# A change to a kernel

A Trainium2 kernel in raw Bass. Each change is traced through the code before it is run; then its result is given, and at the end why.

## The inputs

From the reference program:

~~~python
kernel_name = 'mk_flamingo_gated_d1_seqx_r8_bb7a4f'
~~~

The reference program's inputs, by name, type and shape:

~~~text
x: float32 [16, 128, 256]
ctx_2048: float32 [16, 128, 256]
g_xattn: float32 [1]
g_ffn: float32 [1]
L0_xattn_time_decay: float32 [256]
L0_xattn_time_first: float32 [256]
L0_ffn_gate_w: float32 [16, 256]
L0_ffn_w_gate: float32 [16, 176, 256]
L0_ffn_w_up: float32 [16, 176, 256]
L0_ffn_w_down: float32 [16, 256, 176]
~~~

## The kernel

This version passes the check below.

~~~python
from contextlib import ExitStack
import concourse.bass as bass
from concourse import mybir
F32 = mybir.dt.float32
F32R = mybir.dt.float32r
ALU = mybir.AluOpType
ACT = mybir.ActivationFunctionType
AX = mybir.AxisListType
P = 128
SEQS, STEPS, CH = 16, 128, 256
EXPERTS, FEAT, TOPK = 16, 176, 6
CC = CH // P
TOKENS = SEQS * STEPS
MAIN = 384
TOK = 512
BLOCKS = (TOKENS - TOK) // MAIN + 1
TILES = EXPERTS * FEAT // P
WCOLS = 3 * CH
STAGE = 4
PAD = EXPERTS + 2
EPS = 1e-5
EARLY = 9
EARLY_LN = 5
W_FIRST = 11
RECIPS = 4
def owners(j):
    f0, f1 = j * P, (j + 1) * P
    return [(e, max(f0, e * FEAT) - f0, min(f1, (e + 1) * FEAT) - f0) for e in range(f0 // FEAT, (f1 - 1) // FEAT + 1)]
class Signal:
    def __init__(self, sem, per):
        self.sem, self.per = sem, per
    def at(self, b, k=None):
        return b * self.per + (self.per if k is None else k)
def first(b):
    return isinstance(b, int) and b == 0
def width(b):
    return TOK if isinstance(b, int) and b == BLOCKS - 1 else MAIN
def program(nc, x_tok, x_chan, v_chan, w_all, gate_w, decay_u, gates, out):
    cw_rows = nc.dram_tensor("cw_rows", (BLOCKS, EXPERTS, TOK), F32, kind="Internal").ap()
    with ExitStack() as ctx:
        def sb(name, shape, dt=F32):
            return ctx.enter_context(nc.sbuf_tensor(name, shape, dt))
        def signal(name, per=1):
            return Signal(ctx.enter_context(nc.semaphore(name)), per)
        w_hi = sb("w_hi", [P, TILES, WCOLS], F32R)
        w_lo = sb("w_lo", [P, TILES, WCOLS], F32R)
        w_raw = sb("w_raw", [P, STAGE, WCOLS])
        xk = sb("xk", [P, TOK // STEPS, CH])
        v_a = sb("v_a", [P, CC * TOK])
        x_x1 = sb("x_x1", [P, CC * TOK])
        e1_h = sb("e1_h", [P, CC * TOK])
        b_h = sb("b_h", [P, CC * TOK])
        e2_den = sb("e2_den", [P, CC * TOK])
        num_y = sb("num_y", [P, CC * TOK])
        decay = sb("decay", [P, CC * TOK])
        x1 = sb("x1", [P, CC * TOK])
        h_hi = sb("h_hi", [P, CC, TOK], F32R)
        h_lo = sb("h_lo", [P, CC, TOK], F32R)
        cw_b = sb("cw_b", [P, 2, TOK])
        a32 = sb("a32", [P, 2, TOK])
        a_hi = sb("a_hi", [P, 2, TOK], F32R)
        a_lo = sb("a_lo", [P, 2, TOK], F32R)
        ident = sb("ident", [P, P])
        gw = sb("gw", [P, CC, EXPERTS])
        params = sb("params", [P, 2, CC])
        g_raw = sb("g_raw", [P, 2])
        g_tanh = sb("g_tanh", [P, 2])
        decay_col = sb("decay_col", [P, 2, CC])
        u_min = sb("u_min", [P, CC])
        u_max = sb("u_max", [P, CC])
        c1 = sb("c1", [P, CC])
        minus_half = sb("minus_half", [P, TOK // STEPS])
        carrier = sb("carrier", [P, 1])
        v0 = sb("v0", [P, CC * TOK // STEPS])
        bn = sb("bn", [P, TOK // STEPS, 6])
        mv = sb("mv", [P, TOK // STEPS, 2])
        var_eps = sb("var_eps", [P, TOK // STEPS])
        rs = sb("rs", [P, TOK // STEPS])
        lmax = sb("lmax", [P, TOK // STEPS])
        lsub = sb("lsub", [P, TOK // STEPS, EXPERTS])
        ex = sb("ex", [P, TOK // STEPS, PAD])
        esum = sb("esum", [P, TOK // STEPS])
        rsum = sb("rsum", [P, TOK // STEPS])
        top = sb("top", [P, TOK // STEPS, 8])
        rest = sb("rest", [P, TOK // STEPS, PAD])
        cw = sb("cw", [P, TOK // STEPS, EXPERTS])
        def chan(buf, b):
            return buf[:, 0:CC * width(b)].rearrange("p (c t) -> p c t", c=CC)
        def seqs(buf, b):
            return buf[:, 0:CC * width(b)].rearrange("p (s t) -> p s t", t=STEPS)
        def flat(buf, b):
            return buf[:, 0:CC * width(b)]
        def tokm(buf, b):
            return buf[:, 0:CC * width(b)].rearrange("p (n c) -> p n c", c=CH)
        ps_gate = ctx.enter_context(nc.psum_tensor("ps_gate", [P, 2, TOK], F32))
        ps_up = ctx.enter_context(nc.psum_tensor("ps_up", [P, 2, TOK], F32))
        ps_y = ctx.enter_context(nc.psum_tensor("ps_y", [P, CC, TOK], F32))
        ps_mix = ctx.enter_context(nc.psum_tensor("ps_mix", [P, CC, TOK], F32))
        ps_tok = ps_mix[:, :, :].rearrange("p c (n k) -> p (c n) k", k=CH)
        params_in = signal("params_in")
        w_in = [signal(f"w_in{i}") for i in range(STAGE)]
        w_hi_ready, w_lo_ready = signal("w_hi_ready"), signal("w_lo_ready")
        ident_zero, ident_ready, half_ready = signal("ident_zero"), signal("ident_ready"), signal("half_ready")
        dve_const, act_const, decay_exp, u_ready = (signal("dve_const"), signal("act_const"),
                                                    signal("decay_exp"), signal("u_ready"))
        xk_in, v_in, x_in = signal("xk_in", 16), signal("v_in", 16), signal("x_in", 16)
        k_bn, k_mv, k_eps, k_rs, k_norm = (signal("k_bn"), signal("k_mv"), signal("k_eps"),
                                          signal("k_rs"), signal("k_norm"))
        k_turned, e1_ready, e2_ready = signal("k_turned"), signal("e1_ready"), signal("e2_ready")
        ev_ready, ev2_ready, v0_kept = signal("ev_ready"), signal("ev2_ready"), signal("v0_kept")
        sum_a, sum_b, num_ready, den_ready = (signal("sum_a"), signal("sum_b"), signal("num_ready"),
                                              signal("den_ready"))
        rden_ready, y_ready, y0_ready, x1_new = (signal("rden_ready"), signal("y_ready"), signal("y0_ready"),
                                                 signal("x1_new"))
        x1_turned, h_bn, h_mv, h_eps, h_rs, h_norm = (signal("x1_turned"), signal("h_bn"), signal("h_mv"),
                                                     signal("h_eps"), signal("h_rs"), signal("h_norm"))
        h_turned, h_ready, logits_ready = signal("h_turned"), signal("h_ready"), signal("logits_ready")
        lmax_ready, lsub_ready, ex_ready = signal("lmax_ready"), signal("lsub_ready"), signal("ex_ready")
        esum_ready, rsum_ready, top_ready, top_cut = (signal("esum_ready"), signal("rsum_ready"),
                                                      signal("top_ready"), signal("top_cut"))
        rest_ready, cw_raw, cw_ready = signal("rest_ready"), signal("cw_raw"), signal("cw_ready")
        cw_turned, cw_copied, cw_stored = signal("cw_turned"), signal("cw_copied"), signal("cw_stored", 16)
        h_hi_ready, h_lo_ready, x1_kept = signal("h_hi_ready", CC), signal("h_lo_ready", CC), signal("x1_kept")
        gate_done, up_done, down_done = signal("gate_done", TILES), signal("up_done", TILES), signal("down_done", TILES)
        silu_ready, gu_ready, act_ready = signal("silu_ready", TILES), signal("gu_ready", TILES), signal("act_ready", TILES)
        a_hi_ready, a_lo_ready = signal("a_hi_ready", TILES), signal("a_lo_ready", TILES)
        cw_in = [signal(f"cw_in{i}", 16 * sum(len(owners(j)) for j in range(i, TILES, 2))) for i in range(2)]
        out_ready, stored = signal("out_ready"), signal("stored", 16)
        def cw_arrived(b, j):
            return cw_in[j % 2].at(b, 16 * sum(len(owners(i)) for i in range(j % 2, j + 1, 2)))
        block = ctx.enter_context(nc.Block())
        @block.sync
        def _(sp):
            def load_w(j):
                if j >= STAGE:
                    sp.wait_ge(w_lo_ready.sem, j - STAGE + 1)
                sp.dma_start(w_raw[:, j % STAGE, :], w_all[j]).then_inc(w_in[j % STAGE].sem, 16)
            def store_cw(b):
                sp.wait_ge(cw_copied.sem, cw_copied.at(b))
                sp.dma_start(cw_rows[bass.ds(b, 1), :, 0:width(b)].rearrange("a e t -> (a e) t"),
                             e2_den[0:EXPERTS, 0:width(b)]).then_inc(cw_stored.sem, 16)
            def spread_cw(b, j):
                n = b * TILES + j
                if j == 0:
                    sp.wait_ge(cw_stored.sem, cw_stored.at(b))
                if not (first(b) and j < 2):
                    sp.wait_ge(act_ready.sem, n - 1)
                for e, p0, p1 in owners(j):
                    row = cw_rows[bass.ds(b, 1), e, 0:width(b)]
                    sp.dma_start(cw_b[p0:p1, j % 2, 0:width(b)],
                                 row.broadcast_to([p1 - p0, width(b)])).then_inc(cw_in[j % 2].sem, 16)
            def store_result(b):
                sp.wait_ge(out_ready.sem, out_ready.at(b))
                sp.dma_start(out[:, :, bass.ds(b * MAIN, width(b))], chan(x1, b)).then_inc(stored.sem, 16)
            def tiles(b):
                for j in range(2, TILES):
                    spread_cw(b, j)
                    if first(b) and j - 2 + EARLY + STAGE < TILES:
                        load_w(j - 2 + EARLY + STAGE)
            def through(b):
                tiles(b)
                store_cw(b + 1)
                spread_cw(b + 1, 0)
                spread_cw(b + 1, 1)
                store_result(b)
            sp.dma_start(params[:, :, :], decay_u).then_inc(params_in.sem, 16)
            sp.dma_start(gw[:, :, :], gate_w).then_inc(params_in.sem, 16)
            sp.dma_start(g_raw[:, 0:1], gates[0:1].partition_broadcast(P)).then_inc(params_in.sem, 16)
            sp.dma_start(g_raw[:, 1:2], gates[1:2].partition_broadcast(P)).then_inc(params_in.sem, 16)
            for j in range(W_FIRST):
                load_w(j)
            store_cw(0)
            spread_cw(0, 0)
            spread_cw(0, 1)
            for j in range(W_FIRST, EARLY + STAGE):
                load_w(j)
            through(0)
            with sp.Fori(1, BLOCKS - 2) as b:
                through(b)
            through(BLOCKS - 2)
            tiles(BLOCKS - 1)
            store_result(BLOCKS - 1)
            sp.wait_ge(stored.sem, stored.at(BLOCKS - 1))
        @block.tensor
        def _(pe):
            def product(dst, pairs, start, stop):
                for i, ((s_hi, s_lo), (m_hi, m_lo)) in enumerate(pairs):
                    nc.tensor.matmul(dst, s_hi, m_hi, start=start and i == 0, stop=False)
                    nc.tensor.matmul(dst, s_hi, m_lo, start=False, stop=False)
                    last = nc.tensor.matmul(dst, s_lo, m_hi, start=False, stop=stop and i == len(pairs) - 1)
                return last
            def weights(j, part, c):
                cols = slice(part * CH + c * P, part * CH + (c + 1) * P)
                return w_hi[:, j, cols], w_lo[:, j, cols]
            def turn_k(b):
                pe.wait_ge(k_norm.sem, k_norm.at(b))
                if not first(b):
                    pe.wait_ge(cw_copied.sem, cw_copied.at(b - 1))
                for c in range(CC):
                    for n in range(width(b) // P):
                        mm = nc.tensor.transpose(ps_mix[:, c, n * P:(n + 1) * P], xk[:, n, c * P:(c + 1) * P],
                                                 ident[:, :])
                mm.then_inc(k_turned.sem, 1)
            def turn_x1(b):
                pe.wait_ge(x1_new.sem, x1_new.at(b))
                pe.wait_ge(e2_ready.sem, e2_ready.at(b))
                for n in range(width(b) // P):
                    for c in range(CC):
                        mm = nc.tensor.transpose(ps_tok[:, n, c * P:(c + 1) * P],
                                                 chan(x_x1, b)[:, c, n * P:(n + 1) * P], ident[:, :])
                mm.then_inc(x1_turned.sem, 1)
            def turn_h(b):
                pe.wait_ge(h_norm.sem, h_norm.at(b))
                for c in range(CC):
                    for n in range(width(b) // P):
                        mm = nc.tensor.transpose(ps_mix[:, c, n * P:(n + 1) * P],
                                                 tokm(e1_h, b)[:, n, c * P:(c + 1) * P], ident[:, :])
                mm.then_inc(h_turned.sem, 1)
            def logits(b):
                pe.wait_ge(h_ready.sem, h_ready.at(b))
                for n in range(width(b) // P):
                    for c in range(CC):
                        mm = nc.tensor.matmul(ps_mix[:, 1, n * EXPERTS:(n + 1) * EXPERTS],
                                              chan(b_h, b)[:, c, n * P:(n + 1) * P], gw[:, c, :],
                                              start=(c == 0), stop=(c == CC - 1))
                mm.then_inc(logits_ready.sem, 1)
            def turn_cw(b):
                pe.wait_ge(cw_ready.sem, cw_ready.at(b))
                for n in range(width(b) // P):
                    mm = nc.tensor.transpose(ps_mix[0:EXPERTS, 0, n * P:(n + 1) * P], cw[:, n, :], ident[:, :])
                mm.then_inc(cw_turned.sem, 1)
            def mix(b, slot):
                if slot == 4:
                    turn_k(b)
                if slot == 14:
                    turn_x1(b)
                if slot == 17:
                    turn_h(b)
                if slot == 18:
                    logits(b)
                if slot == 20:
                    turn_cw(b)
            def gate_up(b, j):
                n = b * TILES + j
                h = [(h_hi[:, c, 0:width(b)], h_lo[:, c, 0:width(b)]) for c in range(CC)]
                if first(b):
                    pe.wait_ge(w_lo_ready.sem, j + 1)
                if j == 0:
                    pe.wait_ge(h_lo_ready.sem, h_lo_ready.at(b))
                if not (first(b) and j < 2):
                    pe.wait_ge(silu_ready.sem, n - 1)
                product(ps_gate[:, j % 2, 0:width(b)], [(weights(j, 0, c), h[c]) for c in range(CC)],
                        True, True).then_inc(gate_done.sem, 1)
                if not (first(b) and j < 2):
                    pe.wait_ge(gu_ready.sem, n - 1)
                product(ps_up[:, j % 2, 0:width(b)], [(weights(j, 1, c), h[c]) for c in range(CC)],
                        True, True).then_inc(up_done.sem, 1)
            def down(b, j):
                n = b * TILES + j
                pe.wait_ge(a_lo_ready.sem, n + 1)
                if j == 0 and not first(b):
                    pe.wait_ge(out_ready.sem, out_ready.at(b - 1))
                a = (a_hi[:, j % 2, 0:width(b)], a_lo[:, j % 2, 0:width(b)])
                for c in range(CC):
                    mm = product(ps_y[:, c, 0:width(b)], [(weights(j, 2, c), a)], j == 0, j == TILES - 1)
                mm.then_inc(down_done.sem, 1)
            def tiles(b, ahead):
                for j in range(1, TILES):
                    gate_up(b, j)
                    if j >= 2:
                        down(b, j - 2)
                    if ahead:
                        mix(b + 1, j)
                down(b, TILES - 2)
            def through(b):
                tiles(b, True)
                gate_up(b + 1, 0)
                down(b, TILES - 1)
            pe.wait_ge(ident_ready.sem, 1)
            for slot in range(TILES):
                if slot == 18:
                    pe.wait_ge(params_in.sem, 64)
                if slot == 20:
                    gate_up(0, 0)
                mix(0, slot)
            through(0)
            with pe.Fori(1, BLOCKS - 2) as b:
                through(b)
            through(BLOCKS - 2)
            tiles(BLOCKS - 1, False)
            down(BLOCKS - 1, TILES - 1)
        @block.scalar
        def _(act):
            def load_xk(b):
                n = width(b) // STEPS
                act.dma_start(xk[:, 0:n, :], x_tok[:, bass.ds(b * (MAIN // STEPS), n), :]).then_inc(xk_in.sem, 16)
            def load_v(b):
                act.dma_start(chan(v_a, b), v_chan[:, :, bass.ds(b * MAIN, width(b))]).then_inc(v_in.sem, 16)
            def load_x(b):
                act.dma_start(chan(x_x1, b), x_chan[:, :, bass.ds(b * MAIN, width(b))]).then_inc(x_in.sem, 16)
            def split_w(j):
                act.wait_ge(w_in[j % STAGE].sem, 16 * (j // STAGE + 1))
                nc.scalar.copy(w_hi[:, j, :], w_raw[:, j % STAGE, :]).then_inc(w_hi_ready.sem, 1)
            def exps(b):
                act.wait_ge(k_turned.sem, k_turned.at(b))
                nc.scalar.activation(chan(e1_h, b), ps_mix[:, :, 0:width(b)], ACT.Exp).then_inc(e1_ready.sem, 1)
                if not first(b):
                    act.wait_ge(cw_stored.sem, cw_stored.at(b - 1))
                for c in range(CC):
                    last = nc.scalar.activation(chan(e2_den, b)[:, c, :], ps_mix[:, c, 0:width(b)], ACT.Exp,
                                                bias=u_min[:, c:c + 1])
                last.then_inc(e2_ready.sem, 1)
            def mix(b, slot):
                if slot == 1:
                    if not first(b):
                        act.wait_ge(x1_new.sem, x1_new.at(b - 1))
                    load_xk(b)
                    load_v(b)
                if slot == 4:
                    exps(b)
                if slot == 17:
                    act.wait_ge(h_turned.sem, h_turned.at(b))
                    nc.scalar.copy(chan(b_h, b), ps_mix[:, :, 0:width(b)]).then_inc(h_ready.sem, 1)
                if slot == 18:
                    n = width(b) // STEPS
                    act.wait_ge(lsub_ready.sem, lsub_ready.at(b))
                    nc.scalar.activation(ex[:, 0:n, 0:EXPERTS], lsub[:, 0:n, :], ACT.Exp).then_inc(ex_ready.sem, 1)
                if slot == 20:
                    act.wait_ge(cw_turned.sem, cw_turned.at(b))
                    nc.scalar.copy(e2_den[0:EXPERTS, 0:width(b)],
                                   ps_mix[0:EXPERTS, 0, 0:width(b)]).then_inc(cw_copied.sem, 1)
            def split_h(b):
                if not first(b):
                    act.wait_ge(up_done.sem, up_done.at(b - 1))
                act.wait_ge(h_ready.sem, h_ready.at(b))
                for c in range(CC):
                    nc.scalar.copy(h_hi[:, c, 0:width(b)], chan(b_h, b)[:, c, :]).then_inc(h_hi_ready.sem, 1)
            def keep_x1(b):
                if not first(b):
                    act.wait_ge(stored.sem, stored.at(b - 1))
                act.wait_ge(x1_turned.sem, x1_turned.at(b))
                nc.scalar.copy(flat(x1, b), flat(x_x1, b)).then_inc(x1_kept.sem, 1)
            def tile(b, j):
                n = b * TILES + j
                act.wait_ge(gate_done.sem, n + 1)
                if not (first(b) and j < 2):
                    act.wait_ge(a_lo_ready.sem, n - 1)
                nc.scalar.activation(a32[:, j % 2, 0:width(b)], ps_gate[:, j % 2, 0:width(b)],
                                     ACT.Silu).then_inc(silu_ready.sem, 1)
                if first(b) and j + EARLY < TILES:
                    split_w(j + EARLY)
                if j == TILES - 1 and not (isinstance(b, int) and b == BLOCKS - 1):
                    split_h(b + 1)
                act.wait_ge(act_ready.sem, n + 1)
                if not (first(b) and j < 2):
                    act.wait_ge(down_done.sem, n - 1)
                nc.scalar.copy(a_hi[:, j % 2, 0:width(b)], a32[:, j % 2, 0:width(b)]).then_inc(a_hi_ready.sem, 1)
            def tiles(b, ahead):
                for j in range(1, TILES):
                    tile(b, j)
                    if ahead:
                        mix(b + 1, j)
                    if j == 5:
                        keep_x1(b)
                        if ahead:
                            act.wait_ge(x1_kept.sem, x1_kept.at(b))
                            load_x(b + 1)
            def through(b):
                tiles(b, True)
                tile(b + 1, 0)
            mix(0, 1)
            load_x(0)
            act.wait_ge(params_in.sem, 64)
            nc.scalar.activation(g_tanh[:, :], g_raw[:, :], ACT.Tanh).then_inc(act_const.sem, 1)
            nc.scalar.activation(decay_col[:, 0, :], params[:, 0, :], ACT.Exp).then_inc(decay_exp.sem, 1)
            act.wait_ge(decay_exp.sem, 1)
            nc.scalar.activation(decay_col[:, 1, :], decay_col[:, 0, :], ACT.Exp, scale=-1.0).then_inc(act_const.sem, 1)
            act.wait_ge(u_ready.sem, 2)
            nc.scalar.activation(c1[:, :], u_max[:, :], ACT.Exp, scale=-1.0).then_inc(act_const.sem, 1)
            early = {4: range(0, 7), 17: range(7, 8), 18: range(8, EARLY)}
            for slot in range(2, TILES):
                mix(0, slot)
                if slot == 17:
                    split_h(0)
                for j in early.get(slot, ()):
                    split_w(j)
            tile(0, 0)
            through(0)
            with act.Fori(1, BLOCKS - 2) as b:
                through(b)
            through(BLOCKS - 2)
            tiles(BLOCKS - 1, False)
        @block.gpsimd
        def _(pool):
            def split_w(j):
                pool.wait_ge(w_hi_ready.sem, j + 1)
                nc.gpsimd.tensor_tensor(w_lo[:, j, :], w_raw[:, j % STAGE, :], w_hi[:, j, :].bitcast(F32),
                                        ALU.subtract).then_inc(w_lo_ready.sem, 1)
            def inverse_deviation(b, eps_done, rs_done):
                n = width(b) // STEPS
                pool.wait_ge(eps_done.sem, eps_done.at(b))
                nc.gpsimd.tensor_tensor(rs[:, 0:n], var_eps[:, 0:n], minus_half[:, 0:n], ALU.pow).then_inc(rs_done.sem, 1)
            def weigh_v_new(b):
                pool.wait_ge(v_in.sem, v_in.at(b))
                pool.wait_ge(e2_ready.sem, e2_ready.at(b))
                if not first(b):
                    pool.wait_ge(x1_new.sem, x1_new.at(b - 1))
                nc.gpsimd.tensor_tensor(flat(num_y, b), flat(e2_den, b), flat(v_a, b), ALU.mult).then_inc(ev2_ready.sem, 1)
            def weigh_v(b):
                pool.wait_ge(e1_ready.sem, e1_ready.at(b))
                pool.wait_ge(ev2_ready.sem, ev2_ready.at(b))
                pool.wait_ge(v0_kept.sem, v0_kept.at(b))
                nc.gpsimd.tensor_tensor(flat(v_a, b), flat(e1_h, b), flat(v_a, b), ALU.mult).then_inc(ev_ready.sem, 1)
            def tile(b, j):
                n = b * TILES + j
                pool.wait_ge(a_hi_ready.sem, n + 1)
                nc.gpsimd.tensor_tensor(a_lo[:, j % 2, 0:width(b)], a32[:, j % 2, 0:width(b)],
                                        a_hi[:, j % 2, 0:width(b)].bitcast(F32),
                                        ALU.subtract).then_inc(a_lo_ready.sem, 1)
                if first(b) and j + EARLY < TILES:
                    split_w(j + EARLY)
            def tiles(b, ahead):
                for j in range(1, TILES):
                    if ahead and j == 5:
                        weigh_v_new(b + 1)
                    if ahead and j == 7:
                        weigh_v(b + 1)
                    tile(b, j)
                    if ahead and j == 2:
                        inverse_deviation(b + 1, k_eps, k_rs)
                    if ahead and j == 15:
                        inverse_deviation(b + 1, h_eps, h_rs)
            def through(b):
                tiles(b, True)
                tile(b + 1, 0)
            nc.gpsimd.memset(ident[:, :], 0.0).then_inc(ident_zero.sem, 1)
            pool.wait_ge(ident_zero.sem, 1)
            nc.gpsimd.affine_select(out=ident[:, :], in_=ident[:, :], compare_op=ALU.not_equal, fill=1.0, base=0,
                                    pattern=[[-1, P]], channel_multiplier=1).then_inc(ident_ready.sem, 1)
            nc.gpsimd.memset(minus_half[:, :], -0.5).then_inc(half_ready.sem, 1)
            pool.wait_ge(half_ready.sem, 1)
            inverse_deviation(0, k_eps, k_rs)
            weigh_v_new(0)
            weigh_v(0)
            for j in range(EARLY_LN):
                split_w(j)
            inverse_deviation(0, h_eps, h_rs)
            for j in range(EARLY_LN, EARLY):
                split_w(j)
            tile(0, 0)
            through(0)
            with pool.Fori(1, BLOCKS - 2) as b:
                through(b)
            through(BLOCKS - 2)
            tiles(BLOCKS - 1, False)
        @block.vector
        def _(dve):
            def statistics(b, src, bn_done, mv_done, eps_done):
                n = width(b) // STEPS
                for i in range(n):
                    last = nc.vector.bn_stats(bn[:, i, :], src[:, i, :])
                last.then_inc(bn_done.sem, 1)
                dve.wait_ge(bn_done.sem, bn_done.at(b))
                nc.vector.memset(carrier[:, :], 0.0)
                for i in range(n):
                    last = nc.vector.bn_aggr(mv[:, i, :], bn[:, i, :])
                last.then_inc(mv_done.sem, 1)
                dve.wait_ge(mv_done.sem, mv_done.at(b))
                nc.vector.tensor_scalar(var_eps[:, 0:n], mv[:, 0:n, 1], EPS, None, ALU.add).then_inc(eps_done.sem, 1)
            def normalise(b, dst, src, rs_done, norm_done):
                n = width(b) // STEPS
                dve.wait_ge(rs_done.sem, rs_done.at(b))
                for i in range(n):
                    last = nc.vector.tensor_scalar(dst[:, i, :], src[:, i, :], mv[:, i, 0:1], rs[:, i:i + 1],
                                                   ALU.subtract, ALU.mult)
                last.then_inc(norm_done.sem, 1)
            def decayed_sums(b, dst, src, done):
                nc.vector.tensor_tensor_scan(flat(dst, b), decay[:, TOK - width(b):TOK + width(b)], flat(src, b),
                                             0.0, ALU.mult, ALU.add).then_inc(done.sem, 1)
            def add_sums(b, dst, sums, done):
                n = width(b) // STEPS
                for c in range(CC):
                    s = slice(c * n, (c + 1) * n)
                    last = nc.vector.scalar_tensor_tensor(seqs(dst, b)[:, s, 1:STEPS], seqs(sums, b)[:, s, 0:STEPS - 1],
                                                          c1[:, c:c + 1], seqs(dst, b)[:, s, 1:STEPS], ALU.mult, ALU.add)
                last.then_inc(done.sem, 1)
            def route(b):
                n = width(b) // STEPS
                dve.wait_ge(ex_ready.sem, ex_ready.at(b))
                nc.vector.tensor_reduce(esum[:, 0:n], ex[:, 0:n, 0:EXPERTS], AX.X, ALU.add).then_inc(esum_ready.sem, 1)
                for i in range(n):
                    last = nc.vector.max(top[:, i, :], ex[:, i, :])
                last.then_inc(top_ready.sem, 1)
                dve.wait_ge(top_ready.sem, top_ready.at(b))
                nc.vector.memset(top[:, 0:n, TOPK:8], -1.0).then_inc(top_cut.sem, 1)
                dve.wait_ge(top_cut.sem, top_cut.at(b))
                dve.wait_ge(esum_ready.sem, esum_ready.at(b))
                nc.vector.reciprocal(rsum[:, 0:n], esum[:, 0:n]).then_inc(rsum_ready.sem, 1)
                for i in range(n):
                    last = nc.vector.match_replace(rest[:, i, :], top[:, i, :], ex[:, i, :], 0.0)
                last.then_inc(rest_ready.sem, 1)
                dve.wait_ge(rest_ready.sem, rest_ready.at(b))
                nc.vector.tensor_tensor(cw[:, 0:n, :], ex[:, 0:n, 0:EXPERTS], rest[:, 0:n, 0:EXPERTS],
                                        ALU.subtract).then_inc(cw_raw.sem, 1)
                dve.wait_ge(cw_raw.sem, cw_raw.at(b))
                dve.wait_ge(rsum_ready.sem, rsum_ready.at(b))
                nc.vector.tensor_tensor(cw[:, 0:n, :], cw[:, 0:n, :],
                                        rsum[:, 0:n].unsqueeze(2).to_broadcast([P, n, EXPERTS]),
                                        ALU.mult).then_inc(cw_ready.sem, 1)
            def mix(b, slot):
                n = width(b) // STEPS
                if slot == 2:
                    dve.wait_ge(xk_in.sem, xk_in.at(b))
                    statistics(b, xk, k_bn, k_mv, k_eps)
                if slot == 3:
                    normalise(b, xk, xk, k_rs, k_norm)
                if slot == 5:
                    dve.wait_ge(v_in.sem, v_in.at(b))
                    nc.vector.tensor_copy(v0[:, 0:CC * n], seqs(v_a, b)[:, :, 0]).then_inc(v0_kept.sem, 1)
                    dve.wait_ge(e1_ready.sem, e1_ready.at(b))
                    decayed_sums(b, b_h, e1_h, sum_b)
                if slot == 7:
                    dve.wait_ge(sum_b.sem, sum_b.at(b))
                    dve.wait_ge(ev2_ready.sem, ev2_ready.at(b))
                    add_sums(b, e2_den, b_h, den_ready)
                if 7 <= slot < 7 + RECIPS:
                    if slot == 7:
                        dve.wait_ge(den_ready.sem, den_ready.at(b))
                    s = slice(CC * n * (slot - 7) // RECIPS, CC * n * (slot - 6) // RECIPS)
                    ins = nc.vector.reciprocal(seqs(e2_den, b)[:, s, 1:STEPS], seqs(e2_den, b)[:, s, 1:STEPS])
                    if slot == 6 + RECIPS:
                        ins.then_inc(rden_ready.sem, 1)
                if slot == 11:
                    dve.wait_ge(ev_ready.sem, ev_ready.at(b))
                    decayed_sums(b, v_a, v_a, sum_a)
                    dve.wait_ge(sum_a.sem, sum_a.at(b))
                    add_sums(b, num_y, v_a, num_ready)
                if slot == 12:
                    dve.wait_ge(rden_ready.sem, rden_ready.at(b))
                    dve.wait_ge(num_ready.sem, num_ready.at(b))
                    nc.vector.tensor_tensor(seqs(num_y, b)[:, :, 1:STEPS], seqs(num_y, b)[:, :, 1:STEPS],
                                            seqs(e2_den, b)[:, :, 1:STEPS], ALU.mult).then_inc(y_ready.sem, 1)
                    nc.vector.tensor_copy(seqs(num_y, b)[:, :, 0], v0[:, 0:CC * n]).then_inc(y0_ready.sem, 1)
                if slot == 13:
                    dve.wait_ge(y_ready.sem, y_ready.at(b))
                    dve.wait_ge(y0_ready.sem, y0_ready.at(b))
                    dve.wait_ge(x_in.sem, x_in.at(b))
                    nc.vector.scalar_tensor_tensor(flat(x_x1, b), flat(num_y, b), g_tanh[:, 0:1], flat(x_x1, b),
                                                   ALU.mult, ALU.add).then_inc(x1_new.sem, 1)
                if slot == 15:
                    dve.wait_ge(x1_turned.sem, x1_turned.at(b))
                    statistics(b, ps_tok, h_bn, h_mv, h_eps)
                if slot == 16:
                    normalise(b, tokm(e1_h, b), ps_tok, h_rs, h_norm)
                if slot == 18:
                    dve.wait_ge(logits_ready.sem, logits_ready.at(b))
                    rows = ps_mix[:, 1, 0:n * EXPERTS].rearrange("p (n e) -> p n e", n=n)
                    nc.vector.tensor_reduce(lmax[:, 0:n], rows, AX.X, ALU.max).then_inc(lmax_ready.sem, 1)
                    dve.wait_ge(lmax_ready.sem, lmax_ready.at(b))
                    nc.vector.tensor_tensor(lsub[:, 0:n, :], rows,
                                            lmax[:, 0:n].unsqueeze(2).to_broadcast([P, n, EXPERTS]),
                                            ALU.subtract).then_inc(lsub_ready.sem, 1)
                if slot == 19:
                    route(b)
            def split_h(b):
                for c in range(CC):
                    dve.wait_ge(h_hi_ready.sem, h_hi_ready.at(b, c + 1))
                    nc.vector.tensor_tensor(h_lo[:, c, 0:width(b)], chan(b_h, b)[:, c, :],
                                            h_hi[:, c, 0:width(b)].bitcast(F32),
                                            ALU.subtract).then_inc(h_lo_ready.sem, 1)
            def result(b):
                dve.wait_ge(down_done.sem, down_done.at(b))
                dve.wait_ge(x1_kept.sem, x1_kept.at(b))
                nc.vector.scalar_tensor_tensor(chan(x1, b), ps_y[:, :, 0:width(b)], g_tanh[:, 1:2], chan(x1, b),
                                               ALU.mult, ALU.add).then_inc(out_ready.sem, 1)
            def tile(b, j):
                n = b * TILES + j
                a = a32[:, j % 2, 0:width(b)]
                dve.wait_ge(silu_ready.sem, n + 1)
                dve.wait_ge(up_done.sem, n + 1)
                nc.vector.tensor_tensor(a, a, ps_up[:, j % 2, 0:width(b)], ALU.mult).then_inc(gu_ready.sem, 1)
                dve.wait_ge(gu_ready.sem, n + 1)
                dve.wait_ge(cw_in[j % 2].sem, cw_arrived(b, j))
                nc.vector.tensor_tensor(a, a, cw_b[:, j % 2, 0:width(b)], ALU.mult).then_inc(act_ready.sem, 1)
            def tiles(b, ahead):
                for j in range(1, TILES):
                    tile(b, j)
                    if ahead:
                        mix(b + 1, j)
                if ahead:
                    split_h(b + 1)
            def through(b):
                tiles(b, True)
                tile(b + 1, 0)
                result(b)
            nc.vector.memset(decay[:, :], 0.0).then_inc(dve_const.sem, 1)
            nc.vector.memset(ex[:, :, EXPERTS:PAD], -1.0).then_inc(dve_const.sem, 1)
            dve.wait_ge(params_in.sem, 64)
            nc.vector.tensor_scalar(u_min[:, :], params[:, 1, :], 0.0, None, ALU.min).then_inc(u_ready.sem, 1)
            nc.vector.tensor_scalar(u_max[:, :], params[:, 1, :], 0.0, None, ALU.max).then_inc(u_ready.sem, 1)
            mix(0, 2)
            mix(0, 3)
            dve.wait_ge(act_const.sem, 3)
            dve.wait_ge(dve_const.sem, 2)
            for c in range(CC):
                part = decay[:, c * TOK:(c + 1) * TOK].rearrange("p (s t) -> p s t", t=STEPS)[:, :, 1:STEPS]
                nc.vector.tensor_scalar(part, part, decay_col[:, 1, c:c + 1], None, ALU.add).then_inc(dve_const.sem, 1)
            dve.wait_ge(dve_const.sem, 2 + CC)
            for slot in range(4, TILES):
                mix(0, slot)
                if slot == 17:
                    split_h(0)
            tile(0, 0)
            through(0)
            with dve.Fori(1, BLOCKS - 2) as b:
                through(b)
            through(BLOCKS - 2)
            tiles(BLOCKS - 1, False)
            result(BLOCKS - 1)
def kernel(x, ctx_2048, g_xattn, g_ffn, L0_xattn_time_decay, L0_xattn_time_first,
           L0_ffn_gate_w, L0_ffn_w_gate, L0_ffn_w_up, L0_ffn_w_down):
    import numpy as np
    import concourse.bacc as bacc
    from concourse.bass_utils import run_bass_kernel_spmd
    def chan_major(a):
        return np.ascontiguousarray(np.asarray(a).reshape(TOKENS, CC, P).transpose(2, 1, 0))
    def row_tiles(a):
        return a.reshape(TILES, P, CC, P).transpose(0, 3, 2, 1).reshape(TILES, P, CH)
    w_gate, w_up, w_down = np.asarray(L0_ffn_w_gate), np.asarray(L0_ffn_w_up), np.asarray(L0_ffn_w_down)
    arrays = {
        "x_tok": np.ascontiguousarray(np.asarray(x).transpose(1, 0, 2)),
        "x_chan": chan_major(x),
        "v_chan": chan_major(ctx_2048),
        "w_all": np.ascontiguousarray(np.concatenate(
            [row_tiles(w_gate), row_tiles(w_up), w_down.transpose(0, 2, 1).reshape(TILES, P, CH)], axis=2)),
        "gate_w": np.ascontiguousarray(np.asarray(L0_ffn_gate_w).reshape(EXPERTS, CC, P).transpose(2, 1, 0)),
        "decay_u": np.ascontiguousarray(np.stack(
            [np.asarray(L0_xattn_time_decay), np.asarray(L0_xattn_time_first)]).reshape(2, CC, P).transpose(2, 0, 1)),
        "gates": np.concatenate([np.asarray(g_xattn), np.asarray(g_ffn)]),
    }
    nc = bacc.Bacc("TRN2", target_bir_lowering=False, num_devices=1)
    args = [nc.dram_tensor(name, a.shape, mybir.dt.from_np(a.dtype), kind="ExternalInput").ap()
            for name, a in arrays.items()]
    out = nc.dram_tensor("out", (P, CC, TOKENS), F32, kind="ExternalOutput").ap()
    program(nc, *args, out)
    r = run_bass_kernel_spmd(nc, [arrays], core_ids=[0])
    return np.ascontiguousarray(r.results[0]["out"].transpose(2, 1, 0)).reshape(SEQS, STEPS, CH)
~~~

## The check

Each version is built for the chip and then run in the instruction-level simulator with its race detector on. The run must end, and the outputs must be finite and agree with the reference within bounds. A version can fail by a data race, a semaphore race, a deadlock, NaN or inf, wrong values, a read of memory that it has not written, or a refusal by the build. The simulator fills memory that was never written with NaN and refuses most reads of bytes that still belong to an earlier tile. The race detector takes semaphore waits and drains, with what follows from them, as order. Queue order serves between TensorE's matmuls and transposes, except in the row-tile case below; on another engine it does not order a compute instruction's write after an earlier compute instruction's read, whatever the distance. It also counts as data races, when nothing orders them, two engines on one PSUM bank and 32-partition quadrant, reads included; two matmuls from different row tiles of one tiling mode into one bank and quadrant; and two Pool instructions in which different Q7 cores both read or both write the same 16 partitions, the cores being counted from each operand's start partition. A wait on an engine's compute instruction covers its earlier compute instructions. Most reads of SBUF or PSUM bytes last written under another tensor's name are refused, padding included.

## Change 1, to the kernel above

~~~diff
--- before.py
+++ after.py
@@ -31,6 +31,11 @@
         self.sem, self.per = sem, per
     def at(self, b, k=None):
         return b * self.per + (self.per if k is None else k)
+class SeqSignal(Signal):
+    def __init__(self, sem):
+        super().__init__(sem, MAIN // STEPS)
+    def at(self, b, k=None):
+        return b * self.per + (width(b) // STEPS if k is None else k)
 def first(b):
     return isinstance(b, int) and b == 0
 def width(b):
@@ -42,6 +47,8 @@
             return ctx.enter_context(nc.sbuf_tensor(name, shape, dt))
         def signal(name, per=1):
             return Signal(ctx.enter_context(nc.semaphore(name)), per)
+        def seq_signal(name):
+            return SeqSignal(ctx.enter_context(nc.semaphore(name)))
         w_hi = sb("w_hi", [P, TILES, WCOLS], F32R)
         w_lo = sb("w_lo", [P, TILES, WCOLS], F32R)
         w_raw = sb("w_raw", [P, STAGE, WCOLS])
@@ -105,15 +112,15 @@
                                                     signal("decay_exp"), signal("u_ready"))
         xk_in, v_in, x_in = signal("xk_in", 16), signal("v_in", 16), signal("x_in", 16)
         k_bn, k_mv, k_eps, k_rs, k_norm = (signal("k_bn"), signal("k_mv"), signal("k_eps"),
-                                          signal("k_rs"), signal("k_norm"))
+                                          signal("k_rs"), seq_signal("k_norm"))
         k_turned, e1_ready, e2_ready = signal("k_turned"), signal("e1_ready"), signal("e2_ready")
         ev_ready, ev2_ready, v0_kept = signal("ev_ready"), signal("ev2_ready"), signal("v0_kept")
         sum_a, sum_b, num_ready, den_ready = (signal("sum_a"), signal("sum_b"), signal("num_ready"),
                                               signal("den_ready"))
         rden_ready, y_ready, y0_ready, x1_new = (signal("rden_ready"), signal("y_ready"), signal("y0_ready"),
-                                                 signal("x1_new"))
-        x1_turned, h_bn, h_mv, h_eps, h_rs, h_norm = (signal("x1_turned"), signal("h_bn"), signal("h_mv"),
-                                                     signal("h_eps"), signal("h_rs"), signal("h_norm"))
+                                                 seq_signal("x1_new"))
+        x1_turned, h_bn, h_mv, h_eps, h_rs, h_norm = (seq_signal("x1_turned"), signal("h_bn"), signal("h_mv"),
+                                                     signal("h_eps"), signal("h_rs"), seq_signal("h_norm"))
         h_turned, h_ready, logits_ready = signal("h_turned"), signal("h_ready"), signal("logits_ready")
         lmax_ready, lsub_ready, ex_ready = signal("lmax_ready"), signal("lsub_ready"), signal("ex_ready")
         esum_ready, rsum_ready, top_ready, top_cut = (signal("esum_ready"), signal("rsum_ready"),
@@ -193,27 +200,27 @@
                 cols = slice(part * CH + c * P, part * CH + (c + 1) * P)
                 return w_hi[:, j, cols], w_lo[:, j, cols]
             def turn_k(b):
-                pe.wait_ge(k_norm.sem, k_norm.at(b))
                 if not first(b):
                     pe.wait_ge(cw_copied.sem, cw_copied.at(b - 1))
-                for c in range(CC):
-                    for n in range(width(b) // P):
+                for n in range(width(b) // P):
+                    pe.wait_ge(k_norm.sem, k_norm.at(b, n + 1))
+                    for c in range(CC):
                         mm = nc.tensor.transpose(ps_mix[:, c, n * P:(n + 1) * P], xk[:, n, c * P:(c + 1) * P],
                                                  ident[:, :])
                 mm.then_inc(k_turned.sem, 1)
             def turn_x1(b):
-                pe.wait_ge(x1_new.sem, x1_new.at(b))
                 pe.wait_ge(e2_ready.sem, e2_ready.at(b))
                 for n in range(width(b) // P):
+                    pe.wait_ge(x1_new.sem, x1_new.at(b, n + 1))
                     for c in range(CC):
                         mm = nc.tensor.transpose(ps_tok[:, n, c * P:(c + 1) * P],
                                                  chan(x_x1, b)[:, c, n * P:(n + 1) * P], ident[:, :])
-                mm.then_inc(x1_turned.sem, 1)
+                    mm.then_inc(x1_turned.sem, 1)
             def turn_h(b):
-                pe.wait_ge(h_norm.sem, h_norm.at(b))
-                for c in range(CC):
-                    for n in range(width(b) // P):
-                        mm = nc.tensor.transpose(ps_mix[:, c, n * P:(n + 1) * P],
+                for n in range(width(b) // P):
+                    pe.wait_ge(h_norm.sem, h_norm.at(b, n + 1))
+                    for c in range(CC):
+                        mm = nc.tensor.transpose(ps_tok[:, n, c * P:(c + 1) * P],
                                                  tokm(e1_h, b)[:, n, c * P:(c + 1) * P], ident[:, :])
                 mm.then_inc(h_turned.sem, 1)
             def logits(b):
@@ -320,7 +327,9 @@
                     exps(b)
                 if slot == 17:
                     act.wait_ge(h_turned.sem, h_turned.at(b))
-                    nc.scalar.copy(chan(b_h, b), ps_mix[:, :, 0:width(b)]).then_inc(h_ready.sem, 1)
+                    n = width(b) // STEPS
+                    nc.scalar.copy(chan(b_h, b).rearrange("p c (n t) -> p c n t", t=STEPS),
+                                   ps_tok[:, 0:n, :].rearrange("p n (c t) -> p c n t", c=CC)).then_inc(h_ready.sem, 1)
                 if slot == 18:
                     n = width(b) // STEPS
                     act.wait_ge(lsub_ready.sem, lsub_ready.at(b))
@@ -407,10 +416,9 @@
                     pool.wait_ge(x1_new.sem, x1_new.at(b - 1))
                 nc.gpsimd.tensor_tensor(flat(num_y, b), flat(e2_den, b), flat(v_a, b), ALU.mult).then_inc(ev2_ready.sem, 1)
             def weigh_v(b):
-                pool.wait_ge(e1_ready.sem, e1_ready.at(b))
-                pool.wait_ge(ev2_ready.sem, ev2_ready.at(b))
-                pool.wait_ge(v0_kept.sem, v0_kept.at(b))
-                nc.gpsimd.tensor_tensor(flat(v_a, b), flat(e1_h, b), flat(v_a, b), ALU.mult).then_inc(ev_ready.sem, 1)
+                pool.wait_ge(v_in.sem, v_in.at(b))
+                pool.wait_ge(sum_b.sem, sum_b.at(b))
+                nc.gpsimd.tensor_tensor(flat(e1_h, b), flat(e1_h, b), flat(v_a, b), ALU.mult).then_inc(ev_ready.sem, 1)
             def tile(b, j):
                 n = b * TILES + j
                 pool.wait_ge(a_hi_ready.sem, n + 1)
@@ -455,9 +463,10 @@
             tiles(BLOCKS - 1, False)
         @block.vector
         def _(dve):
-            def statistics(b, src, bn_done, mv_done, eps_done):
+            def statistics(b, src, arrived, bn_done, mv_done, eps_done):
                 n = width(b) // STEPS
                 for i in range(n):
+                    dve.wait_ge(arrived.sem, arrived.at(b, i + 1) if arrived is x1_turned else arrived.at(b))
                     last = nc.vector.bn_stats(bn[:, i, :], src[:, i, :])
                 last.then_inc(bn_done.sem, 1)
                 dve.wait_ge(bn_done.sem, bn_done.at(b))
@@ -471,9 +480,8 @@
                 n = width(b) // STEPS
                 dve.wait_ge(rs_done.sem, rs_done.at(b))
                 for i in range(n):
-                    last = nc.vector.tensor_scalar(dst[:, i, :], src[:, i, :], mv[:, i, 0:1], rs[:, i:i + 1],
-                                                   ALU.subtract, ALU.mult)
-                last.then_inc(norm_done.sem, 1)
+                    nc.vector.tensor_scalar(dst[:, i, :], src[:, i, :], mv[:, i, 0:1], rs[:, i:i + 1],
+                                            ALU.subtract, ALU.mult).then_inc(norm_done.sem, 1)
             def decayed_sums(b, dst, src, done):
                 nc.vector.tensor_tensor_scan(flat(dst, b), decay[:, TOK - width(b):TOK + width(b)], flat(src, b),
                                              0.0, ALU.mult, ALU.add).then_inc(done.sem, 1)
@@ -510,8 +518,7 @@
             def mix(b, slot):
                 n = width(b) // STEPS
                 if slot == 2:
-                    dve.wait_ge(xk_in.sem, xk_in.at(b))
-                    statistics(b, xk, k_bn, k_mv, k_eps)
+                    statistics(b, xk, xk_in, k_bn, k_mv, k_eps)
                 if slot == 3:
                     normalise(b, xk, xk, k_rs, k_norm)
                 if slot == 5:
@@ -532,7 +539,9 @@
                         ins.then_inc(rden_ready.sem, 1)
                 if slot == 11:
                     dve.wait_ge(ev_ready.sem, ev_ready.at(b))
-                    decayed_sums(b, v_a, v_a, sum_a)
+                    dve.wait_ge(v0_kept.sem, v0_kept.at(b))
+                    dve.wait_ge(ev2_ready.sem, ev2_ready.at(b))
+                    decayed_sums(b, v_a, e1_h, sum_a)
                     dve.wait_ge(sum_a.sem, sum_a.at(b))
                     add_sums(b, num_y, v_a, num_ready)
                 if slot == 12:
@@ -545,11 +554,12 @@
                     dve.wait_ge(y_ready.sem, y_ready.at(b))
                     dve.wait_ge(y0_ready.sem, y0_ready.at(b))
                     dve.wait_ge(x_in.sem, x_in.at(b))
-                    nc.vector.scalar_tensor_tensor(flat(x_x1, b), flat(num_y, b), g_tanh[:, 0:1], flat(x_x1, b),
-                                                   ALU.mult, ALU.add).then_inc(x1_new.sem, 1)
+                    for i in range(n):
+                        t = slice(i * STEPS, (i + 1) * STEPS)
+                        nc.vector.scalar_tensor_tensor(chan(x_x1, b)[:, :, t], chan(num_y, b)[:, :, t], g_tanh[:, 0:1],
+                                                       chan(x_x1, b)[:, :, t], ALU.mult, ALU.add).then_inc(x1_new.sem, 1)
                 if slot == 15:
-                    dve.wait_ge(x1_turned.sem, x1_turned.at(b))
-                    statistics(b, ps_tok, h_bn, h_mv, h_eps)
+                    statistics(b, ps_tok, x1_turned, h_bn, h_mv, h_eps)
                 if slot == 16:
                     normalise(b, tokm(e1_h, b), ps_tok, h_rs, h_norm)
                 if slot == 18:
@@ -595,10 +605,10 @@
                 result(b)
             nc.vector.memset(decay[:, :], 0.0).then_inc(dve_const.sem, 1)
             nc.vector.memset(ex[:, :, EXPERTS:PAD], -1.0).then_inc(dve_const.sem, 1)
+            mix(0, 2)
             dve.wait_ge(params_in.sem, 64)
             nc.vector.tensor_scalar(u_min[:, :], params[:, 1, :], 0.0, None, ALU.min).then_inc(u_ready.sem, 1)
             nc.vector.tensor_scalar(u_max[:, :], params[:, 1, :], 0.0, None, ALU.max).then_inc(u_ready.sem, 1)
-            mix(0, 2)
             mix(0, 3)
             dve.wait_ge(act_const.sem, 3)
             dve.wait_ge(dve_const.sem, 2)
~~~

### Trace

1. Hunks in diff order.
- `SeqSignal`: `per` = 3, `at(b)` = 3b + width/128.
- `seq_signal` is a new helper. `k_norm`, `x1_new`, `x1_turned` and `h_norm` become sequence counters.
- `turn_k`: loops swapped, with a `k_norm` wait per n.
- `turn_x1`: an `x1_new` wait and an `x1_turned` increment per n.
- `turn_h`: an `h_norm` wait per n, and the output moves to `ps_tok[:, n, ...]`.
- ACT slot 17: `b_h` is copied from `ps_tok` through 4-D views.
- `weigh_v`: writes `e1_h` instead of `v_a`, with waits `v_in` and `sum_b`.
- `statistics`: a wait per i. `normalise`: an increment per i.
- Slot 11: scans `e1_h` into `v_a`, with two added waits.
- Slot 13: n separate `scalar_tensor_tensor` instructions.
- `mix(0, 2)` moves ahead of the params wait.

2. Do the counts add up? BLOCKS = 5; blocks 0 to 3 have width 384 (n = 3), and block 4 has 512 (n = 4). `x1_new.at(0)` = 3, `at(3)` = 12, `at(4)` = 16. The Fori runs b = 1, 2 and looks ahead symbolically to at most 3, whose width is MAIN. `at(b, n + 1)` in block 4 gives 13 to 16. Producers add one per sequence: three per block, then four. The remaining `x1_new.at(b - 1)` waits in ACT and Pool give 3, 6, 9, 12, which are full counts of the block before. The counts are sound.

3. `turn_k`: does a transpose read an `xk` slice before it is normalised? Transpose n waits for `k_norm` = 3b + n + 1, and `normalise` writes `dst[:, i, :]` in order with its own increment. The later in-place writes touch other slices of `xk`. The output goes to both banks of `ps_mix`; `cw_copied.at(b - 1)` still precedes every transpose, and DVE reads no `ps_mix` in slots 2 to 5. This closes.

4. `weigh_v` on `e1_h`: do other readers of the old `e1_h` remain? `decayed_sums(b, b_h, e1_h, sum_b)` is the one earlier reader, and `pool.wait_ge(sum_b.sem, ...)` covers it and, ahead of it in that queue, the `e1_ready` wait. It also covers the `v0` copy. The scan in slot 11 writes `v_a` after `ev_ready`, whose instruction read `v_a`, and after `ev2_ready`. The later `normalise` into `e1_h` follows the wait on `sum_a`. The values are the same product e1·v. No cycle arises: slot 5 of DVE needs only `v_in` and `e1_ready`.

5. The `b_h` copy: `ps_tok[:, n, c*P + t]` goes to `b_h[c][n][t]`, a partition dim and three free dims on both sides, fp32. With n = 3 the source view covers n = 0, 1, 2, all written by `turn_h`. The layout agrees with what `logits` reads.

6. Bank layout of `ps_tok`: the rearrangement is `"p c (n k) -> p (c n) k"` with k = 256. One bank is 512 fp32, so sequences 0 and 1 lie in the first bank of `ps_mix`, and 2 and 3 in the second. Two sequences share one bank on all four quadrants. The Trainium skill's PSUM page says the hardware does not arbitrate between TensorE writes and VectorE reads of one bank and quadrant, even at disjoint columns.

7. `turn_x1` against `statistics`: can DVE read sequence 0 while PE writes sequence 1? PE transposes n = 0, increments `x1_turned` to 3b + 1, waits `x1_new` ≥ 3b + 2, then transposes n = 1 into the same bank. DVE waits `x1_turned` ≥ 3b + 1 and issues `bn_stats` on `ps_tok[:, 0]`. The old wait was on the last transpose.
In a middle trip, DVE runs `tile(b, 15)` before `mix(b + 1, 15)`, and that tile waits `up_done` ≥ 22b + 16. PE issues `gate_up(b, 15)` after `mix(b + 1, 14)`, so that wait covers every transpose of `turn_x1`. It closes for blocks 1 to 4.

8. The prologue has no such tile. PE runs `mix(0, slot)` for slots 0 to 21 with `gate_up(0, 0)` only at slot 20. DVE runs `mix(0, slot)` from slot 4 with no `tile` between. For b = 0: PE's transpose n = 1 needs `x1_new` ≥ 2, raised by the second slot-13 instruction. DVE's `bn_stats` i = 0 needs `x1_turned` ≥ 1, raised by transpose n = 0. Nothing waits from transpose n = 1 to `bn_stats` 0, nor the other way. DVE's third slot-13 instruction may in practice take long enough, but that is timing and no wait. The pair is unordered on one bank and the same quadrants.

9. `normalise` against `turn_h`: can PE overwrite the bank while DVE still reads it? DVE instruction i = 0 reads `ps_tok[:, 0]` and raises `h_norm` to 3b + 1. PE passes `h_norm.at(b, 1)` and writes `ps_tok[:, 0]` in the first bank. DVE's instruction i = 1 reads `ps_tok[:, 1]`, in the same bank, with no wait between it and i = 0. Nor do the bytes matter, since disjoint columns collide too.
Do tile waits order it in a middle trip? Before `turn_h(b + 1)` PE runs `gate_up(b, 17)`, which waits `gu_ready` ≥ 22b + 16, tile 15's first multiply, and `down(b, 15)`, which waits `a_lo_ready` ≥ 22b + 16, again tile 15. Both precede DVE's `mix(b + 1, 16)`. So i = 1 is unordered with the first transpose in every block. For n = 4 the pair i = 3 and transpose n = 2 does the same in the second bank.
Here the overlap is also likely in time: PE starts as soon as i = 0 completes, just as DVE begins i = 1.

10. Remaining places. Slot 13's parts cover disjoint t ranges of `x_x1`, both chunks each, and transpose n reads only range n. `mix(0, 2)` earlier needs `xk_in`, issued by ACT first of all, so no cycle. `logits` writes bank two after `h_ready`, which covers the ACT read.

11. Weighing: counts, values and layouts hold, and no deadlock shows. Two PSUM bank conflicts between PE and DVE are left without a wait: `turn_x1`/`bn_stats` in the prologue, met first, and `turn_h`/`normalise` in every block, the firmer one. The forecast is a data race reported in block 0's prologue.

Verdict before the run: it fails with a data race (chance of passing: 4 in 100).

### Result

The version failed with a data race.

~~~text
PsumBankConflict: PSUM bank conflict (core 0): DVE READ(ps_mix) and the earlier PE WRITE(ps_mix) both use PSUM bank 6, partitions 0-31, and nothing orders them: the earlier instruction is PE instruction #10 and engine DVE is only synchronized with PE instructions through #8.
Prior Instruction I-500 :  PE Matmult out=[dt.float32@ps_mix_set+384:[[1024, 128], [1, 128]]] in=[dt.float32@ident_set:[[128, 128], [1, 128]], dt.float32@x_x1_set+512:[[1024, 128], [1, 128]]] start_tensor_calc=True stop_tensor_calc=True is_transpose=True tile_size=(128, 128) tile_position=(0, 0)  update:S[x1_turned]++1
Current Instruction I-3753 : DVE BNStats wait:S[x1_turned]>=1 out=[dt.float32@bn_set:[[24, 128], [1, 6]]] in=[dt.float32@ps_mix_set:[[1024, 128], [1, 256]]] 
~~~

## Trying a fix

Step 8 found this fault, and step 9 its sibling. PE #10 writes ps_mix+384, sequence 1 in bank 6; DVE's BNStats waits `x1_turned`>=1, reaching only #8, sequence 0. Both handoffs need counts covering every sequence of a bank, while the per-sequence increments can stay.

~~~diff
--- before.py
+++ after.py
@@ -219,5 +219,5 @@
             def turn_h(b):
                 for n in range(width(b) // P):
-                    pe.wait_ge(h_norm.sem, h_norm.at(b, n + 1))
+                    pe.wait_ge(h_norm.sem, h_norm.at(b, min(n // 2 * 2 + 2, width(b) // P)))
                     for c in range(CC):
                         mm = nc.tensor.transpose(ps_tok[:, n, c * P:(c + 1) * P],
@@ -467,5 +467,6 @@
                 n = width(b) // STEPS
                 for i in range(n):
-                    dve.wait_ge(arrived.sem, arrived.at(b, i + 1) if arrived is x1_turned else arrived.at(b))
+                    dve.wait_ge(arrived.sem,
+                                arrived.at(b, min(i // 2 * 2 + 2, n)) if arrived is x1_turned else arrived.at(b))
                     last = nc.vector.bn_stats(bn[:, i, :], src[:, i, :])
                 last.then_inc(bn_done.sem, 1)
~~~

The waits become 2, 2, 3 for width 384 and 2, 2, 4, 4 for width 512, so each bank changes hands only when its last user is covered; the other bank may still be in use. The producers raise every awaited count without waiting on the consumer, so no deadlock arises. The remaining risk is a second fault hidden in the reordered `e1_h` or `v_a` accesses or in the 4-D copy; their recounted orders and layouts hold. Chance of passing: 90 in 100.

The patched version passed the check.

The pass confirms the bank-level waits at both handoffs in the simulator; the patched version was not run on a chip. The patch cures the fault, since each wait now covers every sequence in its bank. It gives up the overlap inside one bank and keeps that between the two. The `turn_h` hunk was not run alone, so the pass does not prove that it was needed. No further place to mend shows.

## Why change 1 failed

The rule goes by bank and quadrant, even where the columns are disjoint. The message gives it, and the Trainium skill's PSUM page supports it. On the chip such a pair overlapping in time raises `PSUM_COLLISION` and can give wrong reads, though no chip run shows it here. In the original kernel one `x1_turned` increment followed the last transpose, and one `h_norm` increment followed the last `tensor_scalar`.

The trace in hindsight. The forecast was right. Step 8 decided it: it named the reported pair in the block 0 prologue, and step 11 put it first. The recount holds: `up_done` ≥ 22b + 16 protects blocks 1 to 4 in step 7, and `gu_ready` ≥ 22b + 16 leaves the pair of step 9 open. That second fault, `turn_h` against `normalise`, was not reported, and no run shows its own failure. The patched version does not have it: transpose 0 waits for count 2 of its block, and transpose 2 of block 4 for count 4. The pass also supports, as far as the simulator goes, the counts, the `e1_h` product, the 4-D copy and the moved `mix(0, 2)`.

To carry over. When one wait on a whole PSUM tensor is split into per-slice waits between any two of TensorE, ScalarE and VectorE, work out which slices share a 2 KiB bank. Check that the waits, with what follows from them, order every pair of accesses by the two engines to the same bank and quadrant, in both directions. Check the prologue separately, where the steady loop's waits may be absent.
